# A change to a kernel

A Trainium2 kernel in raw Bass. Each change is traced through the code before it is run; then its result is given, and at the end why.

## The inputs

From the reference program:

~~~python
kernel_name = 'mk_vit_tower_cls_d1_tok_img256_r4_c111fc'
~~~

The reference program's inputs, by name, type and shape:

~~~text
x: float32 [128, 64, 64, 3]
cls_tok: float32 [1, 1, 64]
L0_tok_fc0_w: float32 [3, 32]
L0_tok_fc0_b: float32 [32]
L0_tok_ln0_g: float32 [32]
L0_tok_ln0_b: float32 [32]
L0_tok_w1r: float32 [4, 32, 32, 12, 12]
L0_tok_w1i: float32 [4, 32, 32, 12, 12]
L0_tok_w2r: float32 [4, 32, 32, 12, 12]
L0_tok_w2i: float32 [4, 32, 32, 12, 12]
L0_tok_conv_w: float32 [4, 32, 32]
L0_tok_conv_b: float32 [4, 32]
L0_tok_ln_g: float32 [4, 32]
L0_tok_ln_b: float32 [4, 32]
L0_tok_fc1_w: float32 [32, 128]
L0_tok_fc1_b: float32 [128]
L0_tok_fc2_w: float32 [128, 64]
L0_tok_fc2_b: float32 [64]
L0_tok_fc3_w: float32 [64, 1]
L0_tok_fc3_b: float32 [1]
L0_attn_W_xproj: float32 [64, 64]
L0_attn_W_xbproj: float32 [16, 64]
L0_attn_W_dt: float32 [64, 16]
L0_attn_b_dt: float32 [64]
L0_attn_A_log: float32 [64, 16]
L0_attn_D_skip: float32 [64]
L0_attn_W_out: float32 [64, 64]
L0_ffn_ln1_w: float32 [64]
L0_ffn_ln2_w: float32 [64]
L0_ffn_wq: float32 [64, 64]
L0_ffn_wk: float32 [32, 64]
L0_ffn_wv: float32 [32, 64]
L0_ffn_wo: float32 [64, 64]
L0_ffn_router_w: float32 [8, 64]
L0_ffn_w1: float32 [8, 170, 64]
L0_ffn_w2: float32 [8, 64, 170]
L0_ffn_w3: float32 [8, 170, 64]
~~~

## The kernel

This version passes the check below. Parts that the changes do not touch are left out, as marked.

~~~python
from contextlib import ExitStack
import concourse.bass as bass
import numpy as np
from concourse import mybir
F32 = mybir.dt.float32
ACT = mybir.ActivationFunctionType
ALU = mybir.AluOpType
AX = mybir.AxisListType
NI = 128
S = 64
C = 32
LAYERS = 4
# ... lines 13 to 67 left out
    for part, w in enumerate((w1r, w1i)):
        out[:, :, part, :, 0:12, :] = np.transpose(w, (0, 4, 1, 3, 2))
    for part, w in enumerate((w2r, w2i)):
        out[:, :, 2 + part, :, 1:13, :] = np.transpose(w, (0, 4, 1, 3, 2))[:, :, :, ::-1, :]
    return out.reshape(w1r.shape[0], NY, 4 * C, NK * C)
def build_tokenizer(nc, io, place, h0, debug=None):
    pairs = NI // 2
    halves = pairs // 2
    with ExitStack() as ctx:
        def sb(name, shape):
            return ctx.enter_context(nc.sbuf_tensor("sb_" + name, shape, F32))
# ... lines 79 to 81 left out
        def const(name):
            r, a, b = place[name]
            return table[0:r, a:b]
# ... lines 85 to 137 left out
        H = [ctx.enter_context(nc.psum_tensor(f"H{j}", [128, CH], F32)) for j in range(4)]
        TC = ctx.enter_context(nc.psum_tensor("TC", [128, CH], F32))
        TP = ctx.enter_context(nc.psum_tensor("TP", [128, CH], F32))
        M = [ctx.enter_context(nc.psum_tensor(f"M{j}", [128, CH], F32)) for j in range(2)]
# ... lines 142 to 226 left out
        def pe_mid(e, P, p, front, back, first, layer):
            it = 2 * P + p
            g0 = 4 * it
            def inverse_x():
# ... lines 231 to 233 left out
                for u in range(2):
                    if first:
                        e.transpose(M[u][0:96, 0:128], image_in[p][:, 96 * u:96 * u + 96],
                                    const("ident")).then_inc(a_done, 1)
                        continue
                    for g in range(4):
                        z = z_in[p][:, 52 * (4 * u + g):52 * (4 * u + g) + 52]
                        for t in range(2):
                            mm = e.matmul(M[u][64 * t:64 * t + 52, 128 * g:128 * g + 128], z, gb[:, t], start=True,
                                          stop=True, skip_group_check=True)
                    mm.then_inc(a_done, 1)
# ... lines 245 to 253 left out
            def inverse_y(j):
# ... lines 255 to 263 left out
                e.matmul(H[j][:, :], const("ga")[at:at + 52, :], v_sb[at:at + 52, CH * (j // 2):CH * (j // 2) + CH],
                         start=False, stop=True, skip_group_check=True).then_inc(h_ready, 1)
            def to_channels(c, q, k):
                e.wait_ge(px_ready, c + 1)
                at_least(e, act_ready, c)
                for u in range(4):
                    mm = e.transpose(TC[:, 128 * u:128 * u + 128], act_px[k % 2][:, 128 * u:128 * u + 128],
                                     const("ident"))
                mm.then_inc(tc_ready, 1)
            def forward_x():
# ... lines 274 to 276 left out
                for u in range(2):
                    for g in range(8):
                        at = 128 * (8 * u + g)
                        mm = e.matmul(M[u][:, 52 * g:52 * g + 52], pix[1 - p][:, at:at + 128], const("f1"),
                                      start=True, stop=True)
                    mm.then_inc(f1_done, 1)
            def forward_y():
                e.wait_ge(f1_ready, 2 * it)
                at_least(e, f2_ready, it - 1)
                for i in range(2):
                    src = f1_sb[:, :].rearrange("p (c i t) -> p c i t", c=16, i=2)[:, :, i, :]
                    mm = e.matmul(TP[64 * i:64 * i + 48, 0:16 * T26], const("f2"), src, start=True, stop=True,
                                  skip_group_check=True)
                mm.then_inc(f2_done, 1)
# ... lines 291 to 310 left out
        def act_mid(e, P, p, front, back, first):
# ... lines 312 to 320 left out
            def gelus(c, q, k):
# ... lines 322 to 326 left out
                dst = pix[q][:, :].rearrange("p (c x) -> p c x", c=16)[:, :, 32 * k:32 * k + 32]
                e.activation(dst, unit[k % 2][:, :].rearrange("p (x c) -> p c x", c=16), gelu).then_inc(pix_ready, 1)
            def channels_out(c, q, k):
# ... lines 330 to 332 left out
                e.activation(act_out[q][:, 512 * k:512 * k + 512], TC[:, :], ACT.Copy).then_inc(act_ready, 1)
            if front:
                for u in range(2):
                    e.wait_ge(a_done, 2 * it + u + 1)
                    if first:
                        e.activation(image_t[0:96, 128 * u:128 * u + 128], M[u][0:96, 0:128],
                                     ACT.Copy).then_inc(v_ready, 1)
                    else:
                        v = v_sb[:, :].rearrange("r (y g c) -> r g y c", g=8, c=4)[:, 4 * u:4 * u + 4]
                        e.activation(v, M[u][0:116, :].rearrange("r (g y c) -> r g y c", g=4, c=4),
                                     ACT.Copy).then_inc(v_ready, 1)
            for j in range(4):
                two, three = (behind(g0, p, j, lag, front, back) for lag in (2, 3))
# ... lines 346 to 358 left out
                if back and j == 2:
                    for u in range(2):
                        e.wait_ge(f1_done, 2 * it + u - 1)
                        e.activation(f1_sb[:, 416 * u:416 * u + 416], M[u][:, 0:416], ACT.Copy).then_inc(f1_ready, 1)
        def dve_mid(e, P, p, front, back, first):
            it = 2 * P + p
            g0 = 4 * it
            def variance(j):
                e.wait_ge(sq_ready, g0 + j + 1)
                e.tensor_reduce(var[j][:, :], square[j % 2][:, :].rearrange("p (y c) -> p y c", c=C + 1), AX.X,
                                ALU.add).then_inc(var_ready, 1)
            def normal(c, k):
# ... lines 371 to 373 left out
                e.tensor_tensor(rows, H[k][:, :].rearrange("p (y c) -> p y c", c=C),
                                rstd[k][:, :].unsqueeze(2).to_broadcast([128, 16, C]), ALU.mult).then_inc(unit_ready, 1)
                e.wait_ge(unit_ready, c + 1)
                e.tensor_tensor(rows, rows, gain_row[:, :].unsqueeze(1).to_broadcast([128, 16, C]),
                                ALU.mult).then_inc(scaled, 1)
                e.wait_ge(scaled, c + 1)
                e.tensor_tensor(rows, rows, shift_row[:, :].unsqueeze(1).to_broadcast([128, 16, C]),
                                ALU.add).then_inc(affine_ready, 1)
# ... lines 382 to 410 left out
        def pe_last(e, P, p, front, back, back2, layer):
# ... lines 412 to 414 left out
            def inverse_x(u):
# ... lines 416 to 421 left out
                for g in range(4):
                    z = z_in[p][:, 52 * (4 * u + g):52 * (4 * u + g) + 52]
                    for t in range(2):
                        mm = e.matmul(H[2][64 * t:64 * t + 52, 128 * g:128 * g + 128], z, gb[:, t], start=True,
                                      stop=True, skip_group_check=True)
                mm.then_inc(a_done, 1)
# ... lines 428 to 436 left out
            def inverse_y(j):
# ... lines 438 to 440 left out
                e.matmul(H[j % 2][:, :], const("ga")[at:at + 52, :], v_sb[at:at + 52, CH * (j // 2):CH * (j // 2) + CH],
                         start=False, stop=True, skip_group_check=True).then_inc(h_ready, 1)
            def to_channels(c, k):
                e.wait_ge(unit_ready, c + 1)
                at_least(e, act_ready, c)
                for u in range(4):
                    mm = e.transpose(TC[:, 128 * u:128 * u + 128], unit[k % 2][:, 128 * u:128 * u + 128],
                                     const("ident"))
                mm.then_inc(tc_ready, 1)
# ... lines 450 to 456 left out
            def dense2_of(c):
                for w in range(2):
                    e.wait_ge(fc1_act, 4 * (c - HEAD0) + 2 * w + 2)
                    for v in range(2):
                        mm = e.matmul(FC1[w][64 * v:64 * v + 64, :], fc2_w[:, :], dense1[2 * w + v][:, :],
                                      start=True, stop=True, skip_group_check=True)
                    mm.then_inc(fc2_done, 1)
            def dense3_of(c):
                e.wait_ge(fc2_act, 2 * (c - HEAD0) + 2)
                for w in range(4):
                    mm = e.matmul(H[2][32 * w:32 * w + 32, :], fc3_pad[:, :], dense2[w][:, :],
                                  start=True, stop=True, skip_group_check=True)
                mm.then_inc(fc3_done, 1)
# ... lines 470 to 516 left out
        def act_last(e, P, p, front, back, back2):
            it = 2 * P + p
            g0 = 4 * it
            def intermediate(u):
                e.wait_ge(a_done, 2 * it + u + 1)
                v = v_sb[:, :].rearrange("r (y g c) -> r g y c", g=8, c=4)[:, 4 * u:4 * u + 4]
                e.activation(v, H[2][0:116, :].rearrange("r (g y c) -> r g y c", g=4, c=4),
                             ACT.Copy).then_inc(v_ready, 1)
# ... lines 525 to 562 left out
        def dve_last(e, P, p, front, back, back2):
# ... lines 564 to 566 left out
            def variance(j):
                e.wait_ge(sq_ready, g0 + j + 1)
                e.tensor_reduce(var[j][:, :], square[j % 2][:, :].rearrange("p (y c) -> p y c", c=C + 1), AX.X,
                                ALU.add).then_inc(var_ready, 1)
            def normal(c, k):
                e.wait_ge(rstd_ready, c + 1)
                at_least(e, tc_ready, c - 1)
                e.tensor_tensor(unit[k % 2][:, :].rearrange("p (y c) -> p y c", c=C),
                                H[k % 2][:, :].rearrange("p (y c) -> p y c", c=C),
                                rstd[k][:, :].unsqueeze(2).to_broadcast([128, 16, C]), ALU.mult).then_inc(unit_ready, 1)
# ... lines 577 to 579 left out
            def copy_heads(half, ago):
                e.wait_ge(fc3_done, 2 * (local - ago) + half + 1)
                at_least(e, st_h[half], 32 * (local - ago))
                e.tensor_scalar(head_rows[half][:, :], H[2][:, :], fc3_bias[:, 0:1], None,
                                ALU.add).then_inc(head_ready, 1)
# ... lines 585 to 613 left out
        def since(eng, s, before, n):
            if not isinstance(n, int) or n > 0:
                eng.wait_ge(s, before + n)
# ... lines 617 to 635 left out
        def pe_mix(e, m, p, layer, more):
# ... lines 637 to 640 left out
            def turn(s):
                k0, n = GROUPS[s]
                since(e, xt_s, 4 * q0, 4 * q + s - 1)
                for k in range(k0, k0 + n):
                    mm = e.transpose(H[s % 2][:, NI * (k - k0):NI * (k - k0) + NI], xv[:, :, k],
                                     const("ident")[0:NI, 0:NI])
                mm.then_inc(xt_pe, 1)
            turn(0)
            for s, (k0, n) in enumerate(GROUPS):
# ... lines 650 to 654 left out
                for k in range(k0, k0 + n):
                    dc = zero and k == 0
                    mm = e.matmul(H[2 + s % 2][0:NI, 128 * (k - k0):128 * (k - k0) + 128],
                                  x_t[s % 2][:, NI * (k - k0):NI * (k - k0) + NI],
                                  w_mix[p][:, 128 * k:128 * k + 128], start=True, stop=not dc, skip_group_check=True)
                    if dc:
                        mm = e.matmul(H[2][0:NI, 0:2 * C], bias_cols[:, 0:NI], const("center_dc"),
                                      start=False, stop=True, skip_group_check=True)
                mm.then_inc(y_pe, 1)
                if more and s == 1:
                    pe_combine(e, m + p, 1 - p, layer)
        def act_mix(e, m, p, layer):
            q, q0 = 2 * m + p, NY * layer
            def turned(s):
# ... lines 669 to 671 left out
                e.activation(x_t[s % 2][:, 0:NI * n], H[s % 2][:, 0:NI * n], ACT.Copy).then_inc(xt_s, 1)
            turned(0)
            for s, (k0, n) in enumerate(GROUPS):
# ... lines 675 to 679 left out
                e.activation(y_sb[p][:, :].rearrange("n (q k a) -> n k q a", k=NK, a=2)[:, k0:k0 + n],
                             H[2 + s % 2][0:NI, 0:128 * n].rearrange("n (k q a) -> n k q a", k=n, a=2),
                             ACT.Copy).then_inc(y_s, 1)
        def dve_center(e, m, p, layer):
# ... lines 684 to 686 left out
            e.tensor_reduce(w_sum[p][:, :], raw, AX.X, ALU.add).then_inc(w_sum_s, 1)
            e.wait_ge(w_sum_s, q0 + q + 1)
            since(e, combined, 4 * q0, 4 * (q - 1))
            e.scalar_tensor_tensor(out=w_cen[p][:, :].rearrange("r (k o) -> r k o", o=C),
                                   in0=w_sum[p][:, :].unsqueeze(2).to_broadcast([128, NK, C]), scalar=-1.0 / C,
                                   in1=raw, op0=ALU.mult, op1=ALU.add).then_inc(w_cen_s, 1)
# ... lines 693 to 714 left out
        def dve_layer(e, n):
            e.wait_ge(layer_in, 160 + 192 * (n + 1))
            e.tensor_copy(conv_rep[:, :].rearrange("o (g c) -> o g c", g=4),
                          conv_raw[:, :].unsqueeze(1).to_broadcast([C, 4, C])).then_inc(conv_set, 1)
            e.tensor_scalar(bias_cols[:, :], ones[0:C, :], bias_raw[:, 0:1], None, ALU.mult).then_inc(conv_set, 1)
# ... lines 720 to 722 left out
            e.tensor_tensor(conv_block[:, :].rearrange("p (g o) -> p g o", g=4),
                            const("maskc").rearrange("p (g o) -> p g o", g=4),
                            conv_col[:, :].unsqueeze(1).to_broadcast([128, 4, C]), ALU.mult).then_inc(conv_set, 1)
        def pe_layer(e, n):
            e.wait_ge(conv_set, 4 * n + 2)
            e.matmul(TP[:, 0:C], conv_rep[:, :], const("center"), start=True, stop=True).then_inc(conv_pe, 1)
# ... lines 729 to 811 left out
        def _(e):
# ... lines 813 to 817 left out
            e.matmul(TP[0:97, 0:C], const("rinp"), fc0_center[:, :], start=True, stop=True).then_inc(prep_pe, 1)
# ... lines 819 to 870 left out
        def _(e):
# ... lines 872 to 880 left out
            e.tensor_reduce(fc0_mean[:, :], fc0_rows[:, :], AX.X, ALU.add).then_inc(set_up, 1)
            e.wait_ge(set_up, 4)
            e.scalar_tensor_tensor(out=fc0_center[:, :], in0=fc0_mean[:, 0:1].to_broadcast([4, C]), scalar=-1.0 / C,
                                   in1=fc0_rows[:, :], op0=ALU.mult, op1=ALU.add).then_inc(set_up, 1)
# ... lines 885 to 887 left out
            e.tensor_tensor(fc0_block[:, :].rearrange("p (y c) -> p y c", c=C),
                            const("maski").unsqueeze(2).to_broadcast([97, 32, C]),
                            fc0_rep[:, :].unsqueeze(1).to_broadcast([97, 32, C]), ALU.mult).then_inc(set_up, 1)
            e.wait_ge(layer_in, 160)
            whole_pass(fori, 0, lambda *at: dve_mid(e, *at), True)
            def body(layer, last):
                dve_layer(e, layer)
                if last:
                    e.wait_ge(param_in, 16 * 13)
                    e.tensor_scalar(fc1_scaled[:, :], fc1_rep[:, :], gain[:, 0:1], None, ALU.mult).then_inc(fold_set, 1)
                    e.wait_ge(fold_pe, 1)
                    e.tensor_tensor(fc1_shifted[:, :], TC[:, 0:1], fc1_bias[:, :], ALU.add).then_inc(fold_set, 1)
# ... lines 900 to 926 left out
T = S + 1
D = S
NS = 16
R = 16
NH, HD, NKV = 4, 16, 2
NE = 8
HID = 170
PARTS = 3
HP = -(-HID // PARTS)
Q = 4
GI = 2 * Q
TOK = Q * T
# ... lines 939 to 1018 left out
def build_block(nc, io, tplace, wplace, eplace, h0, out):
    groups = NI // GI
    with ExitStack() as ctx:
        def sb(name, shape):
            return ctx.enter_context(nc.sbuf_tensor("blk_" + name, shape, F32))
# ... lines 1024 to 1028 left out
        def const(name):
            r, a, b = tplace[name]
            return tables[0:r, a:b]
# ... lines 1032 to 1034 left out
        def expert(name, x, part, width):
            r, a, _ = eplace[name]
            a += width * (PARTS * x + part)
            return experts[0:r, a:a + width]
# ... lines 1039 to 1042 left out
        wskip = sb("wskip", [128, 128])
# ... lines 1044 to 1053 left out
        xn = sb("xn", [128, TOK])
        xf = sb("xf", [128, TOK])
# ... lines 1056 to 1062 left out
        dA = sb("dA", [128, NS * TOK])
        dB = sb("dB", [128, NS * TOK])
# ... lines 1065 to 1068 left out
        un = sb("un", [128, TOK])
# ... lines 1070 to 1073 left out
        kx = dA[:, 0:Q * NH * T]
        sc = dB[0:T, 0:GI * NH * T]
        pt = [sb(f"pt{p}", [T, NH * T]) for p in range(2)]
        v_sb = sb("v", [T, GI * D])
        mx = sb("mx", [T, GI * NH])
        sm = sb("sm", [T, GI * NH])
        rc = sb("rc", [T, GI * NH])
        yn = sb("yn", [T, GI * D])
        yt = sb("yt", [128, TOK])
        x2 = sb("x2", [128, TOK])
        lg = [sb(f"lg{k}", [T, GI * NE]) for k in range(6)]
# ... lines 1085 to 1093 stand in the diff
            mean=2, cen=2, square=3, variance=3, ratio=2, var_eps=4, log=4, guess=4, newton=12, scale=4,
            normed=4, flipped=1, proj=1, soft_mag=2, soft_exp=2, soft_log=2, soft_pos=2, delta=2, du=2, bc=1,
# ... lines 1096 to 1103 stand in the diff
        rows_in = sem("rows_in")
        stored = sem("stored")
        prep = sem("prepared")
        prep_pe = sem("prepared_pe")
        prep_act = sem("prepared_act")
        def wait(e, name, g, c=None):
            e.wait_ge(sig[name], PER[name] * g + (PER[name] if c is None else c))
# ... lines 1111 to 1113 left out
        h0_rows = h0.rearrange("n x y -> (n x y)").rearrange("(g q a w u i x) -> g a u i w q x", q=Q, a=4, w=4, u=4, i=2, x=S)
        out_rows = out.rearrange("(g m) t d -> g t m d", m=GI)
        IMAGES = [(q, i) for q in range(Q) for i in range(2)]
        block = ctx.enter_context(nc.Block())
        @block.sync
        def _(e):
            e.dma_start(tables[:, :], io["block_tables"]).then_inc(loaded, 16)
            e.dma_start(weights[:, :], io["block_weights"]).then_inc(loaded, 16)
            def load(g):
                for i in range(2):
                    for a in range(4):
                        for u in range(4):
                            at = D * i + 16 * a + 4 * u
                            e.dma_start(by_token(h_in[at:at + 4, :])[:, :, 1:T], h0_rows[g][a, u, i]).then_inc(rows_in, 16)
            def store(g):
                if isinstance(g, int):
                    wait(e, "fin", g)
                e.dma_start(out_rows[g], fin[:, :].rearrange("t (m d) -> t m d", m=GI)).then_inc(stored, 16)
            load(0)
            e.dma_start(experts[:, :], io["expert_weights"]).then_inc(experts_in, 16)
            wait(e, "h1", 0)
            load(1)
            with e.Fori(1, groups - 1) as g:
                wait(e, "h1", g)
                store(g - 1)
                e.wait_ge(stored, 16 * g)
                load(g + 1)
            store(groups - 2)
            store(groups - 1)
            e.wait_ge(stored, 16 * groups)
        SLOTS = PARTS * (NE + 1)
        STEPS = 2 * NS + 1
        AHEAD = 7
        def steps(s):
            lo, hi = (AHEAD + k * (STEPS - AHEAD) // SLOTS for k in (s, s + 1))
            return range(0 if s == 0 else lo, hi)
        PAIRED = min(s for s in range(SLOTS) if NS in steps(s)) | 1
# ... lines 1151 to 1153 left out
        def _(e):
            e.wait_ge(loaded, 32)
            e.matmul(B[0][:, 0:128], wt("wxr"), wt("wdt"), start=True, stop=True)
            e.matmul(B[1][:, 0:128], wt("wxb"), wt("wdt"), start=True, stop=True)
            e.matmul(B[2][:, 0:128], wt("wq"), const("rot"), start=True, stop=True)
            e.matmul(B[3][:, 0:128], wt("wk"), const("rot"), start=True, stop=True).then_inc(prep_pe, 1)
            e.wait_ge(prep, 8)
            def norm(g, k, centred, src):
                if centred:
# ... lines 1163 to 1202 stand in the diff
                e.matmul(B[1][:, 0:TOK], w_delta_b[:, :], xf[:, :], start=True, stop=True)
                e.matmul(B[2][:, 0:TOK], wt("wx"), xn[:, :], start=True, stop=True).then_inc(sig["proj"], 1)
                wait(e, "bc", g)
                def spread(row, bank):
                    return e.matmul(B[bank][:, 0:TOK], select[:, 128 * row:128 * row + 128], bc[:, :],
                                    start=True, stop=True)
                def scan_step(i):
                    n = i if i < NS else i - NS
                    if i < NS:
                        if n == 1:
                            wait(e, "soft_pos", g)
                        if n >= 2:
# ... lines 1215 to 1223 stand in the diff
                    if n < NS:
# ... lines 1225 to 1230 stand in the diff
                                 start=False, stop=True).then_inc(sig["scan_out"], 1)
                for s in range(SLOTS):
                    for i in steps(s):
                        scan_step(i)
                    if before is not None:
                        experts_slot(before, s)
            def attention_phase(g):
# ... lines 1238 to 1240 left out
                for b, w in enumerate((wt("wq_t"), wq_rot[:, :], wt("wk_t"), wk_rot[:, :])):
                    if b == 2:
                        wait(e, "var_eps", g, 3)
                    mm = e.matmul(B[b][:, 0:TOK], w, un[:, :], start=True, stop=True)
                mm.then_inc(sig["qk"], 1)
                for q in range(Q):
                    mm = e.matmul(B[4][0:T, 128 * q:128 * q + 128], un[:, T * q:T * q + T], wt("wv"),
                                  start=True, stop=True, skip_group_check=True)
                mm.then_inc(sig["v"], 1)
# ... lines 1250 to 1257 left out
                for m in range(GI + 1):
                    if m < GI:
                        if m % Q == 0:
                            wait(e, "expd", g, m // Q + 1)
                        if m >= 2:
                            wait(e, "p_copied", g, m - 1)
                        for h in range(NH):
                            mm = e.transpose(B[m % 2][0:T, T * h:T * h + T],
                                             sc[:, T * (NH * m + h):T * (NH * m + h) + T], const("ident")[0:T, 0:T])
                        mm.then_inc(sig["p_turned"], 1)
                    if m > 0:
                        wait(e, "p_copied", g, m)
                        for h in range(NH):
                            at = D * (m - 1) + HD * h
                            mm = e.matmul(B[5][0:T, at:at + HD], pt[(m - 1) % 2][:, T * h:T * h + T],
                                          v_sb[:, at:at + HD], start=True, stop=True, skip_group_check=True)
                mm.then_inc(sig["yv"], 1)
                wait(e, "y_norm", g)
                for m, (q, i) in enumerate(IMAGES):
                    mm = e.matmul(B[2][64 * i:64 * i + 64, T * q:T * q + T], yn[:, D * m:D * m + D],
                                  const("ident")[0:T, 0:T], start=True, stop=True, skip_group_check=True)
                mm.then_inc(sig["y_turned"], 1)
# ... lines 1280 to 1284 left out
                for q in range(Q):
                    mm = e.matmul(B[6][0:T, 2 * NE * q:2 * NE * (q + 1)], un[:, T * q:T * q + T], wt("router"),
                                  start=True, stop=True, skip_group_check=True)
                mm.then_inc(sig["router"], 1)
            scan_phase(0, None)
            attention_phase(0)
# ... lines 1291 to 1296 stand in the diff
        def _(e):
            e.wait_ge(loaded, 32)
            e.preload_act_table_set("natural_log_exp_and_others")
            e.activation(neg_a[:, :], wt("a_log"), ACT.Exp).then_inc(prep_act, 1)
            def norm(g, k):
                if k < 2:
                    wait(e, "cen", g, k + 1)
                elif k == 3:
                    wait(e, "x2", g)
                if k != 2:
                    src = (cen, cen, None, x2)[k]
                    e.activation(sqr[:, :], src[:, :], ACT.Square).then_inc(sig["square"], 1)
                wait(e, "var_eps", g, k + 1)
# ... lines 1310 to 1315 stand in the diff
                    wait(e, "up", g, n + 1)
# ... lines 1317 to 1325 stand in the diff
                    e.activation(mag[k][:, :], B[k][:, 0:TOK], ACT.Abs, bias=wt("b_dt")).then_inc(sig["soft_mag"], 1)
                for k in range(2):
                    wait(e, "soft_mag", g, k + 1)
                    e.activation(soft[k][:, :], mag[k][:, :], ACT.Exp, scale=-1.0).then_inc(sig["soft_exp"], 1)
                for k in range(2):
                    wait(e, "soft_exp", g, k + 1)
                    e.activation(mag[k][:, :], soft[k][:, :], ACT.Ln, bias=1.0).then_inc(sig["soft_log"], 1)
                wait(e, "delta", g, 1)
                for n in range(NS):
                    e.activation(dA[:, TOK * n:TOK * n + TOK], delta[0][:, :], ACT.Exp,
                                 scale=neg_a[:, n:n + 1]).then_inc(sig["decay"], 1)
                if before is not None:
                    experts_phase(before)
            def attention_phase(g):
# ... lines 1340 to 1342 left out
                e.activation(v_sb[:, :], B[4][0:T, :], ACT.Copy).then_inc(sig["v_copied"], 1)
                for half in range(2):
                    wait(e, "shifted", g, half + 1)
                    rows_h = sc[:, Q * NH * T * half:Q * NH * T * (half + 1)]
                    e.activation(rows_h, rows_h, ACT.Exp).then_inc(sig["expd"], 1)
                for m in range(GI):
                    wait(e, "p_turned", g, m + 1)
                    e.activation(pt[m % 2][:, :], B[m % 2][0:T, 0:NH * T], ACT.Copy).then_inc(sig["p_copied"], 1)
                wait(e, "y_turned", g)
                e.activation(yt[:, :], B[2][:, 0:TOK], ACT.Copy).then_inc(sig["y_copied"], 1)
                norm(g, 3)
                wait(e, "gate", g, 2)
                e.activation(lg[1][:, :], lg[0][:, :], ACT.Exp).then_inc(sig["gate_exp"], 1)
            scan_phase(0, None)
            attention_phase(0)
# ... lines 1358 to 1363 stand in the diff
            e.wait_ge(prep_pe, 1)
            for k, w in enumerate((w_delta, w_delta_b, wq_rot, wk_rot)):
                e.tensor_copy(w[:, :], B[k][:, 0:128]).then_inc(prep, 1)
# ... lines 1367 to 1372 stand in the diff
                                   .to_broadcast([128, 2, D]))
            cp.then_inc(prep, 1)
            e.tensor_copy(by_token(h_in[:, :])[:, :, 0:1], wt("cls").unsqueeze(1).to_broadcast([128, Q, 1]))\
                .then_inc(prep, 1)
            def norm(g, k, src, dst, eps, weight):
                if k < 2:
# ... lines 1379 to 1381 left out
                if k == 2:
                    e.tensor_tensor(y1[:, :], rs[:, :], rs[:, :], ALU.mult).then_inc(sig["ratio"], 1)
                    wait(e, "ratio", g, 1)
                    e.tensor_tensor(y1[:, :], y1[:, :], B[2][:, 0:TOK], ALU.mult).then_inc(sig["ratio"], 1)
                    wait(e, "ratio", g, 2)
                    e.tensor_scalar(ve[:, :], y1[:, :], eps, None, ALU.add).then_inc(sig["var_eps"], 1)
                else:
                    wait(e, "variance", g, SQUARED[k] + 1)
                    e.tensor_scalar(ve[:, :], B[2][:, 0:TOK], eps, None, ALU.add).then_inc(sig["var_eps"], 1)
                wait(e, "guess", g, k + 1)
                e.tensor_tensor(y1[:, :], y0[:, :], y0[:, :], ALU.mult).then_inc(sig["newton"], 1)
                wait(e, "newton", g, 3 * k + 1)
                e.tensor_tensor(rs[:, :], y1[:, :], ve[:, :], ALU.mult).then_inc(sig["newton"], 1)
                wait(e, "newton", g, 3 * k + 2)
                e.tensor_scalar(y1[:, :], rs[:, :], -0.5, 1.5, ALU.mult, ALU.add).then_inc(sig["newton"], 1)
                wait(e, "newton", g, 3 * k + 3)
                e.tensor_tensor(rs[:, :], y1[:, :], y0[:, :], ALU.mult).then_inc(sig["scale"], 1)
                wait(e, "scale", g, k + 1)
                if weight is None:
                    e.tensor_tensor(dst[:, :], src[:, :], rs[:, :], ALU.mult).then_inc(sig["normed"], 1)
                else:
                    e.scalar_tensor_tensor(out=dst[:, :], in0=src[:, :], scalar=weight, in1=rs[:, :],
                                           op0=ALU.mult, op1=ALU.mult).then_inc(sig["normed"], 1)
            def e8(ap):
# ... lines 1406 to 1436 stand in the diff
                e.tensor_copy(by_token(xf[:, :]), by_token(xn[:, :])[:, :, ::-1]).then_inc(sig["flipped"], 1)
                wait(e, "soft_mag", g)
                for k in range(2):
                    e.tensor_scalar(pos[k][:, :], B[k][:, 0:TOK], wt("b_dt"), 0.0, ALU.add, ALU.max)\
                        .then_inc(sig["soft_pos"], 1)
                for k in range(2):
                    wait(e, "soft_pos", g, k + 1)
                    wait(e, "soft_log", g, k + 1)
                    e.tensor_tensor(delta[k][:, :], pos[k][:, :], mag[k][:, :], ALU.add).then_inc(sig["delta"], 1)
                for k, (dst, src) in enumerate(((du, xn), (dub, xf))):
                    wait(e, "delta", g, k + 1)
                    e.tensor_tensor(dst[:, :], delta[k][:, :], src[:, :], ALU.mult).then_inc(sig["du"], 1)
                wait(e, "du", g)
                def scan_step(i):
                    n = i if i < NS else i - NS
                    if i < NS:
                        wait(e, "bcast", g, n + 1)
                        e.tensor_tensor(dB[:, TOK * n:TOK * n + TOK], B[(3, 0)[n % 2]][:, 0:TOK], du[:, :], ALU.mult)
                        if n >= 2:
                            wait(e, "input", g, n - 1)
                        e.tensor_tensor(dB2[n % 2][:, :], B[(4, 1)[n % 2]][:, 0:TOK], dub[:, :], ALU.mult)\
                            .then_inc(sig["drive"], 1)
                        return
                    if n == 0:
# ... lines 1461 to 1464 left out
                        e.tensor_tensor_scan(dB[:, :], dA[:, :], dB[:, :], 0.0, ALU.mult, ALU.add)\
                            .then_inc(sig["scan"], 1)
                        wait(e, "scan", g)
                    if n < NS:
                        wait(e, "c_cast", g, n + 1)
                        e.tensor_tensor(dB[:, TOK * n:TOK * n + TOK], dB[:, TOK * n:TOK * n + TOK],
                                        B[3 + n % 2][:, 0:TOK], ALU.mult).then_inc(sig["read"], 1)
                for s in range(SLOTS):
                    for i in steps(s):
                        scan_step(i)
# ... lines 1475 to 1480 stand in the diff
                norm(g, 1, h1, r, EPS, None)
                wait(e, "normed", g, 2)
                norm(g, 2, r, un, 1e-6, wt("ln1"))
                wait(e, "qk", g)
                for k, dst in enumerate((qf, kf)):
                    cos = const("cos").unsqueeze(1).to_broadcast([128, Q, T])
                    sin = const("sin").unsqueeze(1).to_broadcast([128, Q, T])
                    if k:
                        wait(e, "rope", g, 3)
                    e.tensor_tensor(by_token(dst[:, :]), by_token(B[2 * k][:, 0:TOK]), cos, ALU.mult)\
                        .then_inc(sig["rope"], 1)
                    e.tensor_tensor(by_token(tmp[:, :]), by_token(B[2 * k + 1][:, 0:TOK]), sin, ALU.mult)\
                        .then_inc(sig["rope"], 1)
                    wait(e, "rope", g, 3 * k + 2)
                    e.tensor_tensor(dst[:, :], dst[:, :], tmp[:, :], ALU.add).then_inc(sig["rope"], 1)
                for i in range(2):
                    e.tensor_scalar(q_image[i][:, :], qf[:, :], const("image")[:, i:i + 1], None, ALU.mult)\
                        .then_inc(sig["q_image"], 1)
                wait(e, "rope", g)
                for q in range(Q):
                    e.tensor_tensor(kx[:, NH * T * q:NH * T * (q + 1)].rearrange("p (h t) -> p h t", t=T),
                                    kf[:, T * q:T * q + T].unsqueeze(1).to_broadcast([128, NH, T]),
                                    const("heads").unsqueeze(2).to_broadcast([128, NH, T]), ALU.mult)\
                        .then_inc(sig["kx"], 1)
                rows_v = sc.rearrange("t (m s) -> t m s", s=T)
                for m in range(GI):
                    wait(e, "scores", g, m + 1)
                    e.tensor_tensor(rows_v[:, NH * m:NH * m + NH, :],
                                    B[m % 4][0:T, 0:NH * T].rearrange("t (h s) -> t h s", s=T),
                                    const("causal").unsqueeze(1).to_broadcast([T, NH, T]), ALU.add)\
                        .then_inc(sig["masked"], 1)
                def half_of(h):
                    cols = slice(Q * NH * h, Q * NH * (h + 1))
                    return rows_v[:, cols, :], mx[:, cols], sm[:, cols]
                for h in range(2):
                    rows_h, peak_h, _ = half_of(h)
                    wait(e, "masked", g, Q * (h + 1))
# ... lines 1518 to 1521 left out
                for h in range(2):
                    rows_h, _, sum_h = half_of(h)
                    wait(e, "expd", g, h + 1)
                    e.tensor_reduce(sum_h, rows_h, AX.X, ALU.add).then_inc(sig["total"], 1)
# ... lines 1526 to 1534 left out
                e.tensor_tensor(x2[:, :], r[:, :], B[3][:, 0:TOK], ALU.add).then_inc(sig["x2"], 1)
                wait(e, "x2", g)
                norm(g, 3, x2, un, 1e-6, wt("ln2"))
                e.tensor_tensor(res[:, :], h1[:, :], x2[:, :], ALU.add).then_inc(sig["residual"], 1)
                count = [0]
                def step(ins):
                    count[0] += 1
                    ins.then_inc(sig["gate"], 1)
                    wait(e, "gate", g, count[0])
# ... lines 1544 to 1548 left out
                wait(e, "gate_exp", g)
# ... lines 1550 to 1577 left out
        def _(e):
            with e.Fori(0, groups) as g:
                for n in range(NS):
                    wait(e, "drive", g, n + 1)
                    e.tensor_tensor(dB[:, TOK * n:TOK * n + TOK], dB[:, TOK * n:TOK * n + TOK], dB2[n % 2][:, :],
                                    ALU.add).then_inc(sig["input"], 1)
                for n in range(1, NS):
                    before = dB[:, 0:TOK] if n == 1 else y_sum[(n - 1) % 2][:, :]
# ... lines 1586 to 1588 left out
                    e.tensor_tensor(y_sum[n % 2][:, :], before, dB[:, TOK * n:TOK * n + TOK],
                                    ALU.add).then_inc(sig["added"], 1)
# ... lines 1591 to 1620 left out
~~~

## The check

Each version is built for the chip and then run in the instruction-level simulator with its race detector on. The run must end, and the outputs must be finite and agree with the reference within bounds. A version can fail by a data race, a semaphore race, a deadlock, NaN or inf, wrong values, a read of memory that it has not written, or a refusal by the build. The simulator fills memory that was never written with NaN and refuses most reads of bytes that still belong to an earlier tile.

## Change 1, to the kernel above

~~~diff
--- before.py
+++ after.py
@@ -1085,9 +1085,11 @@
         st = [sb(f"st{k}", [T, GI]) for k in range(6)]
         silu = [sb(f"silu{p}", [2 * HP, TOK]) for p in range(2)]
         hid = [[sb(f"hid{p}{k}", [2 * HP, TOK]) for k in range(PARTS)] for p in range(2)]
-        acc = sb("acc", [T, GI * D])
-        part = sb("part", [T, GI * D])
+        pick = sb("pick", [2 * NE, NE * 128])
+        gate_t = sb("gate_t", [2 * NE, TOK])
+        ug = [sb(f"ug{p}", [128, TOK]) for p in range(2)]
         res = sb("res", [128, TOK])
+        feat = sb("feat", [128, TOK])
         fin = sb("fin", [T, GI * D])
         B = [ctx.enter_context(nc.psum_tensor(f"bank{j}", [128, 512], F32)) for j in range(8)]
         PER = dict(
@@ -1096,8 +1098,8 @@
             decay=NS, reset=1, bcast=NS, drive=NS, input=NS, scan=1, c_cast=NS, read=NS, added=NS - 1, scan_out=1, h1=1,
             qk=1, v=1, v_copied=1, rope=6, q_image=2, kx=Q, scores=GI, masked=GI, peak=2, shifted=2, expd=2, total=2, recip=1,
             p_turned=GI, p_copied=GI, yv=1, y_norm=1, y_turned=1, y_copied=1, wo=1, x2=1, router=1, gate=21,
-            gate_exp=1, up=PARTS * NE, silu=PARTS * NE, hidden=PARTS * NE, down=NE, gated=NE, summed=NE - 1, residual=1, res_turned=1,
-            fin=1)
+            gate_exp=1, up=PARTS * NE, silu=PARTS * NE, hidden=PARTS * NE, gate_turned=1, gate_rows=1, gate_cast=NE, ug=NE, down=1, residual=1,
+            feat=1, feat_turned=1, fin=1)
         sig = {name: sem(name) for name in PER}
         loaded = sem("weights_loaded")
         experts_in = sem("experts_loaded")
@@ -1163,40 +1165,51 @@
                     e.matmul(B[1][:, 0:TOK], const("mean"), src[:, :], start=True, stop=True).then_inc(sig["mean"], 1)
                 wait(e, "square", g, SQUARED[k] + 1)
                 e.matmul(B[2][:, 0:TOK], const("mean"), sqr[:, :], start=True, stop=True).then_inc(sig["variance"], 1)
+            def gates_turned(g):
+                wait(e, "gate", g)
+                for q in range(Q):
+                    mm = e.transpose(B[3][0:2 * NE, T * q:T * q + T], lg[5][:, 2 * NE * q:2 * NE * (q + 1)],
+                                     const("ident")[0:T, 0:T])
+                mm.then_inc(sig["gate_turned"], 1)
+            def gate_cast(g, x):
+                if x == 0:
+                    wait(e, "gate_rows", g)
+                else:
+                    wait(e, "ug", g, x)
+                e.matmul(B[2][:, 0:TOK], pick[:, 128 * x:128 * x + 128], gate_t[:, :],
+                         start=True, stop=True).then_inc(sig["gate_cast"], 1)
             def experts_slot(g, n):
                 x, k = n // PARTS, n % PARTS
+                if n == 0:
+                    e.wait_ge(experts_in, 16)
+                    gate_cast(g, 0)
                 if x < NE:
-                    if n == 0:
-                        e.wait_ge(experts_in, 16)
-                        wait(e, "gate", g)
-                    else:
+                    if n > 0:
                         wait(e, "hidden", g, n - 1 if n >= PAIRED else n)
                     one, two = pair_of(n)
                     e.matmul(B[one][0:2 * HP, 0:TOK], expert("w1", x, k, 2 * HP), un[:, :], start=True, stop=True)
-                    e.matmul(B[two][0:2 * HP, 0:TOK], expert("w3", x, k, 2 * HP), un[:, :],
+                    if k == 0:
+                        wait(e, "ug", g, x + 1)
+                    e.matmul(B[two][0:2 * HP, 0:TOK], expert("w3", x, k, 2 * HP), ug[x % 2][:, :],
                              start=True, stop=True).then_inc(sig["up"], 1)
+                    if k == 0 and x < NE - 1:
+                        gate_cast(g, x + 1)
                 if x > 0:
                     y = x - 1
-                    if k == 0:
-                        wait(e, "hidden", g, PARTS * x)
-                        if y >= 1:
-                            wait(e, "gated", g, y)
-                    for q in ((0,), (1,), (2, 3))[k]:
-                        for part in range(PARTS):
-                            mm = e.matmul(B[7][0:T, 128 * q:128 * q + 128],
-                                          hid[y % 2][part][:, T * q:T * q + T], expert("w2", y, part, 2 * D),
-                                          start=(part == 0), stop=(part == PARTS - 1), skip_group_check=True)
-                    if k == PARTS - 1:
-                        mm.then_inc(sig["down"], 1)
+                    wait(e, "hidden", g, PARTS * y + k + 1)
+                    mm = e.matmul(B[7][:, 0:TOK], expert("w2", y, k, 2 * D), hid[y % 2][k][:, :],
+                                  start=(y == 0 and k == 0), stop=(n == SLOTS - 1), skip_group_check=True)
                 if n == SLOTS - 1:
-                    wait(e, "gated", g)
+                    mm.then_inc(sig["down"], 1)
+                    wait(e, "feat", g)
                     for q in range(Q):
-                        mm = e.matmul(B[7][0:T, 128 * q:128 * q + 128], res[:, T * q:T * q + T], const("ident"),
-                                      start=True, stop=True, skip_group_check=True)
-                    mm.then_inc(sig["res_turned"], 1)
+                        mm = e.transpose(B[5][0:T, 128 * q:128 * q + 128], feat[:, T * q:T * q + T], const("ident"))
+                    mm.then_inc(sig["feat_turned"], 1)
             def scan_phase(g, before):
                 e.wait_ge(rows_in, 512 * (g + 1))
                 norm(g, 0, True, h_in)
+                if before is not None:
+                    gates_turned(before)
                 wait(e, "normed", g, 1)
                 wait(e, "flipped", g)
                 e.matmul(B[0][:, 0:TOK], w_delta[:, :], xn[:, :], start=True, stop=True)
@@ -1215,9 +1228,6 @@
                             wait(e, "drive", g, n - 1)
                         spread(n, (3, 0)[n % 2])
                         spread(NS + n, (4, 1)[n % 2]).then_inc(sig["bcast"], 1)
-                        if n == NS - 1:
-                            e.matmul(B[2][:, 0:TOK], wskip[:, :], xn[:, :], start=True, stop=False)
-                            e.matmul(B[2][:, 0:TOK], wskip[:, :], xf[:, :], start=False, stop=False)
                         return
                     if n == 0:
                         wait(e, "drive", g)
@@ -1225,6 +1235,11 @@
                         if n >= 2:
                             wait(e, "read", g, n - 1)
                         spread(2 * NS + n, 3 + n % 2).then_inc(sig["c_cast"], 1)
+                    if n == NS - 1:
+                        if before is not None:
+                            wait(e, "ug", before)
+                        e.matmul(B[2][:, 0:TOK], wskip[:, :], xn[:, :], start=True, stop=False)
+                        e.matmul(B[2][:, 0:TOK], wskip[:, :], xf[:, :], start=False, stop=False)
                     if n == NS:
                         wait(e, "added", g)
                         e.matmul(B[2][:, 0:TOK], wt("wout"), y_sum[(NS - 1) % 2][:, :],
@@ -1291,6 +1306,7 @@
             with e.Fori(1, groups) as g:
                 scan_phase(g, g - 1)
                 attention_phase(g)
+            gates_turned(groups - 1)
             for s in range(SLOTS):
                 experts_slot(groups - 1, s)
         @block.scalar
@@ -1310,6 +1326,9 @@
                 e.activation(log[:, :], ve[:, :], ACT.Ln).then_inc(sig["log"], 1)
                 wait(e, "log", g, k + 1)
                 e.activation(y0[:, :], log[:, :], ACT.Exp, scale=-0.5).then_inc(sig["guess"], 1)
+            def gate_rows(g):
+                wait(e, "gate_turned", g)
+                e.activation(gate_t[:, :], B[3][0:2 * NE, 0:TOK], ACT.Copy).then_inc(sig["gate_rows"], 1)
             def experts_phase(g):
                 e.preload_act_table_set("silu_and_others")
                 for n in range(PARTS * NE):
@@ -1317,9 +1336,15 @@
                     if n >= 2:
                         wait(e, "hidden", g, n - 1)
                     e.activation(silu[n % 2][:, :], B[pair_of(n)[0]][0:2 * HP, 0:TOK], ACT.Silu).then_inc(sig["silu"], 1)
+                wait(e, "feat_turned", g)
+                if isinstance(g, int) and g > 0:
+                    e.wait_ge(stored, 16 * g)
+                e.activation(fin[:, :], B[5][0:T, :], ACT.Copy).then_inc(sig["fin"], 1)
                 e.preload_act_table_set("natural_log_exp_and_others")
             def scan_phase(g, before):
                 norm(g, 0)
+                if before is not None:
+                    gate_rows(before)
                 wait(e, "proj", g)
                 e.activation(bc[:, :], B[2][:, 0:TOK], ACT.Copy).then_inc(sig["bc"], 1)
                 for k in range(2):
@@ -1358,6 +1383,7 @@
             with e.Fori(1, groups) as g:
                 scan_phase(g, g - 1)
                 attention_phase(g)
+            gate_rows(groups - 1)
             experts_phase(groups - 1)
         @block.vector
         def _(e):
@@ -1367,6 +1393,10 @@
             e.tensor_scalar(wskip[:, :], wt("wout"), wt("d_skip"), None, ALU.mult).then_inc(prep, 1)
             e.wait_ge(prep_act, 1)
             e.tensor_scalar(neg_a[:, :], neg_a[:, :], -1.0, None, ALU.mult).then_inc(prep, 1)
+            for x in range(NE):
+                e.tensor_copy(pick[:, 128 * x:128 * x + 128].rearrange("p (i d) -> p i d", i=2),
+                              const("ident")[0:2 * NE, 0:2 * NE].rearrange("p (i e) -> p i e", i=2)[:, :, x:x + 1]
+                              .to_broadcast([2 * NE, 2, D]))
             for row in range(3 * NS):
                 cp = e.tensor_copy(select[:, 128 * row:128 * row + 128].rearrange("p (i d) -> p i d", i=2),
                                    const("ident").rearrange("p (i d) -> p i d", i=2)[:, :, row:row + 1]
@@ -1406,31 +1436,22 @@
                 return ap.rearrange("t (m e) -> t m e", e=NE)
             def over(ap):
                 return ap.unsqueeze(2).to_broadcast([T, GI, NE])
-            def gated(g, x):
-                wait(e, "down", g, x + 1)
-                o = B[7][0:T, :].rearrange("t (m d) -> t m d", d=D)
-                w = e8(lg[5][:, :])[:, :, x:x + 1].to_broadcast([T, GI, D])
-                dst = acc if x == 0 else part
-                e.tensor_tensor(dst[:, :].rearrange("t (m d) -> t m d", d=D), o, w, ALU.mult)\
-                    .then_inc(sig["gated"], 1)
-                if x > 0:
-                    wait(e, "gated", g, x + 1)
-                    e.tensor_tensor(acc[:, :], acc[:, :], part[:, :], ALU.add).then_inc(sig["summed"], 1)
-                    wait(e, "summed", g, x)
+            def gate_tokens(g, x):
+                wait(e, "gate_cast", g, x + 1)
+                e.tensor_tensor(ug[x % 2][:, :], un[:, :], B[2][:, 0:TOK], ALU.mult).then_inc(sig["ug"], 1)
             def experts_slot(g, n):
                 x, k = n // PARTS, n % PARTS
-                if k == 0 and x > 1:
-                    gated(g, x - 2)
+                if n == 0:
+                    gate_tokens(g, 0)
+                if k == 1 and x < NE - 1:
+                    gate_tokens(g, x + 1)
                 if x < NE:
                     wait(e, "silu", g, n + 1)
                     e.tensor_tensor(hid[x % 2][k][:, :], silu[n % 2][:, :], B[pair_of(n)[1]][0:2 * HP, 0:TOK],
                                     ALU.mult).then_inc(sig["hidden"], 1)
                 if n == SLOTS - 1:
-                    gated(g, NE - 1)
-                    wait(e, "res_turned", g)
-                    if isinstance(g, int) and g > 0:
-                        e.wait_ge(stored, 16 * g)
-                    e.tensor_tensor(fin[:, :], acc[:, :], B[7][0:T, :], ALU.add).then_inc(sig["fin"], 1)
+                    wait(e, "down", g)
+                    e.tensor_tensor(feat[:, :], res[:, :], B[7][:, 0:TOK], ALU.add).then_inc(sig["feat"], 1)
             def scan_phase(g, before):
                 norm(g, 0, h_in, xn, EPS, None)
                 wait(e, "normed", g, 1)
@@ -1475,6 +1496,8 @@
                     if before is not None:
                         experts_slot(before, s)
                 wait(e, "scan_out", g)
+                if before is not None:
+                    wait(e, "fin", before)
                 e.tensor_tensor(h1[:, :], h_in[:, :], B[2][:, 0:TOK], ALU.add).then_inc(sig["h1"], 1)
             def attention_phase(g):
                 wait(e, "h1", g)
~~~

### Trace

1. Hunks in order.
   - Allocation: `acc` and `part` go. `pick` [16, 1024], `gate_t` [16, 260], two `ug` and `feat` [128, 260] arrive.
   - `PER`: `gated`, `summed` and `res_turned` go. `gate_turned`, `gate_rows`, `gate_cast=NE`, `ug=NE`, `feat` and `feat_turned` arrive, and `down` becomes 1.
   - PE: `gates_turned` (bank 3), `gate_cast` (bank 2), a w3 product on `ug`, one accumulation in bank 7, turns of `feat` into bank 5.
   - PE scan: `wskip` moves from i=15 to i=31, after a wait on `ug`.
   - PE tail: `gates_turned(groups - 1)`.
   - ACT: `gate_rows`, and the `fin` write from bank 5.
   - DVE: `pick` set-up, `gate_tokens`, the `feat` sum, a `fin` wait before `h1`.

2. Space and setup. Per partition, 4096 bytes leave and 4096 + 1040 + 2080 + 1040 = 8256 arrive. The growth is 4160 bytes; the full total cannot be formed from the printed lines. Is `pick` written before PE reads it? Its copies carry no increment, but they precede the `select` copies, whose last one does `cp.then_inc(prep, 1)`. DVE is a strict FIFO with a pipeline flush per op, and PE waits `prep` 8. The source `ident` is covered because DVE waits `prep_pe`, which follows `loaded` 32.

3. Layout. `pick[r, 128x + 64i + d]` is ident[r, 8i + x]. `lg[5][:, 16q:16q+16]` holds images 2q and 2q+1, eight gates each, so the transpose [65,16] to [16,65] gives `gate_t[8i+e, 65q+t]`. The K=16 product therefore puts gate x of image i on partitions 64i to 64i+63, the layout of `un`. Scaling the w3 input by the gate scales the w3 output, which multiplies the silu, so the gated sum over experts is kept. The w2 product has lhsT [114,128] and rhs [114,260], giving [128,260], the layout of `res`. Turning `feat` gives columns 128q + 64i + d = 64m + d, the order that `out_rows` expects. The shapes close.

4. Bank 3. Does `gates_turned` hit a live reader? It waits on `gate` in full, which follows the DVE `x2` read of B[3]. The next PE writer is `spread(0, 3)`. PE first passes `wait(e, "bc", g)`; on ACT, `bc` comes after `gate_rows(before)` in a FIFO queue, so the read of B[3] is done. DVE's next writes of `lg[5]` are in attention, after `soft_mag`, which also follows `gate_rows`. Closed.

5. Bank 2, first trips. `proj` leaves its result in B[2], which ACT reads into `bc`; PE has waited `bc`. After steps 0 to 6, slot 0 runs `gate_cast(g, 0)`, which waits `gate_rows`. DVE after its own steps 0 to 6 runs `gate_tokens(g, 0)`, waits `gate_cast` 1 and increments `ug` to 1. PE issues w1, waits `ug` 1, issues w3, then issues `gate_cast` 1, whose wait on `ug` 1 is already met. In slot 1 DVE meets `gate_cast` 2 and makes `ug` 2. No cycle: each wait is on an earlier item of the other queue.

6. Middle and last trips. For x=3, PE slot 9 waits `ug` 4, made in DVE slot 7 after `gate_cast` 4 from PE slot 6. DVE in slot 10 writes `ug[0]` (token set 4), last read by w3 of expert 2 in slot 8. `gate_cast` 5 is issued in slot 9 after that read, and the skill page on TensorE says MATMULs start and complete in program order, so waiting on it covers the read. The last cast is issued in slot 18 (x=6), and DVE slot 19 brings `ug` to 8.

7. Moved `wskip`. With STEPS 33 and SLOTS 27, step 31 lies in slot 25 (7 + 650//27 = 31) and step 32 in slot 26. Could its `start=True` cut into a gate read? PE waits `ug` at 8·before + 8 first, reached in slot 19, and no cast follows. The `c_cast` for step 31 is issued before that wait, so DVE is not starved. Step 32 adds `wout` to the same group. `xn` and `xf` are now read later, but their next writes come after DVE's `scan_out` wait. With `before` None the wait is skipped and only the `bc` read matters, already waited. Closed.

8. Bank 7. The group starts at y=0, k=0 and ends at n=26. The product at slot n waits `hidden` PARTS·y+k+1 = n-2, which DVE made earlier. The single `start=True` covers all 128 partitions, and later parts use the same columns, so the written bits hold. `hid[y % 2][k]` is rewritten in slot 3y+6+k after a silu that depends on an `up` issued later than the w2 read. DVE reads B[7] only after `down`, now incremented once per group.

9. Bank 5 and `fin`. Can the turns meet an `up` reader? The body of `pair_of` is left out. Whatever pair it gives, `feat` follows every `hidden` on DVE, and each `hidden` follows its silu, so both readers of every pair are finished. ACT reads B[5] after `feat_turned`. The next PE use in attention follows `h1`, and DVE now does `wait(e, "fin", before)` before `h1`. Closed.

10. Overwriting `fin` in the loop. With a register g, ACT skips the `stored` wait. Is the earlier store finished? In loop trip g, sync does `store(g - 1)`, waits `stored` 16·g, then `load(g + 1)`. ACT writes `fin` for group g in scan g+1, behind PE's `rows_in` wait, which needs that load. For group 0 there is no earlier store. The last group waits `stored` 16·(groups-1) explicitly, and `store(groups - 2)` needs only `fin` of groups-2, so it does not cycle. The loop store waits only `h1`; the new `fin` wait places ACT's write before it.

11. End of slot 26 as a cycle. PE signals `scan_out`, then `down`, then waits `feat`. DVE waits `down`, signals `feat`, then waits `scan_out` and `fin`. ACT waits `feat_turned`. All resolve in that order. `res` and `un` were written by DVE in attention ahead of its waited `gate` steps, so their reads see finished writes.

12. Operand rules and the epilogue. `gate_tokens` and the `feat` sum each have one PSUM input; the other input and the output are in SBUF at partition 0. ACT's copies are fp32, and the skill page on ScalarE lists copy in every table set. After the loop, `gates_turned(groups - 1)` waits `gate`, so norm 3's use of B[2] and the `x2` read of B[3] are over before the casts begin.

13. Nothing followed to a failure. The riskiest access is the shared B[2], passing from `bc` to eight gate casts to `wskip`; `wait(e, "ug", before)` closes it. What remains is unseen code (`pair_of` and the attention lines left out) and the unformed space total. The forecast is that the version passes.

Verdict before the run: it passes the check (chance of passing: 88 in 100).

### Result

The version passed the check. It also gave the right result on a Trainium2 chip.

## Why change 1 passed

A near version failed with a data race:

~~~text
RaceCondition: Single-core race (core 0)
WRITE(blk_fin) without proper synchronization with prior op READ(blk_fin) that updates b_stored to 16, but this WRITE only waited on b_stored >= 0. The prior op is SDMA packets on HWDGE queue of SP (qSPDynamicHW) engines 0,1,2,3,4,5,6,7,8,9,10,11,12 (#2139 on engine 0).
Prior Instruction I-6166 :  SP DMACopy out=[dt.float32@out_0_dram_set:R[SP_tmp_6164][[64, 65], [4160, 8], [1, 64]], R64[SP_bcreg1_lo:SP_bcreg1_hi]] in=[dt.float32@blk_fin_set:[[512, 65], [64, 8], [1, 64]], R64[SP_bcreg1_lo:SP_bcreg1_hi]] queue=qSPDynamicHW mode=Copy oob_is_err=True cce_op=AluOpType.bypass single_packet=False ant_dge_precooked=True  update:S[b_stored]+=16
[cut]
~~~

From that version to this one:

~~~diff
--- before.py
+++ after.py
@@ -1497,4 +1497,6 @@
                         experts_slot(before, s)
                 wait(e, "scan_out", g)
+                if before is not None:
+                    wait(e, "fin", before)
                 e.tensor_tensor(h1[:, :], h_in[:, :], B[2][:, 0:TOK], ALU.add).then_inc(sig["h1"], 1)
             def attention_phase(g):
~~~

The weakest place is the handoff of `fin` from its writer to the loop's store. `store` waits on `fin` only when `isinstance(g, int)`. Inside `e.Fori(1, groups - 1)` the argument `g - 1` is a register value, so the store follows `wait(e, "h1", g)` alone. Before the change that sufficed: DVE wrote `fin` itself in its last expert slot, and issued `h1` later on the same strict FIFO queue.

The change moves the `fin` write to ACT, so DVE's order no longer covers it. The two added lines, ending in `wait(e, "fin", before)` ahead of the `h1` sum, make `h1` of group g imply `fin` of group g-1.

The near version lacks exactly those lines. Its message names a store of `blk_fin` with register addresses that raises `b_stored` to 16, so it is the first store, group 0's. The cut message does not name the writing instruction; it is likely ACT's copy into `fin` for group 0. The write for group 1 already sits behind `stored` 16, `load(2)` and PE's `rows_in` wait.

The deciding rule comes from code and message together: a store must be ordered after the write it reads, and here only `h1` carries that order. This version passed in the simulator and on the chip; no chip run of the near version is shown.

The trace in hindsight. The forecast was right. Step 10 decides it: "The loop store waits only `h1`; the new `fin` wait places ACT's write before it" is the order whose absence the near version's race shows. Step 9 uses the same line for bank 5.



Step 13 names bank 2 as the riskiest access, while the near failure lay at `fin`. Step 2 leans partly on DVE's flush, which the skill page on VectorE says is not a data-visibility fence; the later signalled copies on the FIFO queue carry the argument. Step 9 allowed for the left-out `pair_of`; its account of bank 5's next use touches attention lines partly left out. The pass settles the space total left open in step 2.

To carry over. When the last write of a stored buffer moves to another engine, check which semaphore the store really waits on in the loop form, where a guard such as `isinstance(g, int)` skips the direct wait, and whether that semaphore still implies the write.
